# A change to a kernel

A Trainium2 kernel in Tile for eight cores. Each change is traced through the code before it is run; then its result is given, and at the end why.

## The inputs

From the reference program:

~~~python
kernel_name = 'mk_prb_d1_jaxref_r4_9699ae'
_drawn_inputs = setup_float32
def setup_float32(seed: int=0):
    np.random.seed(seed)
    _w = jnp.asarray
    def _L0_attn_setup():
        import jax, jax.numpy as jnp
        import numpy as np
        N_HEADS = 16
        D_MODEL = 256
        SEQ_LEN = 512
        BATCH = 4
        key = jax.random.key(0)
        k1, k2, k3 = jax.random.split(key, 3)
        std = 1.0 / np.sqrt(D_MODEL)
        x = jax.random.normal(k1, (BATCH, SEQ_LEN, D_MODEL), dtype=jnp.float32)
        w_qkv = std * jax.random.normal(k2, (D_MODEL, 3 * D_MODEL), dtype=jnp.float32)
        w_o = std * jax.random.normal(k3, (D_MODEL, D_MODEL), dtype=jnp.float32)
        return {'x': x, 'w_qkv': w_qkv, 'w_o': w_o}
    _L0_attn_in = _L0_attn_setup()
    def _L0_ffn_setup():
        import jax, jax.numpy as jnp
        import numpy as np
        EPS = 1e-09
        key = jax.random.key(0)
        k1, k2, k3, k4 = jax.random.split(key, 4)
        B, T, H, D, E = (2, 512, 256, 256, 8)
        x = jax.random.normal(k1, (B, T, H), dtype=jnp.float32)
        gate_w = jax.random.normal(k2, (E, H), dtype=jnp.float32) * 0.02
        gate_up_proj = jax.random.normal(k3, (E, H, 2 * D), dtype=jnp.float32) * 0.02
        down_proj = jax.random.normal(k4, (E, D, H), dtype=jnp.float32) * 0.02
        return {'x': x, 'gate_w': gate_w, 'gate_up_proj': gate_up_proj, 'down_proj': down_proj}
    _L0_ffn_in = _L0_ffn_setup()
    _d = {'L0_attn_x': _L0_attn_in['x'], 'L0_attn_w_qkv': _L0_attn_in['w_qkv'], 'L0_attn_w_o': _L0_attn_in['w_o'], 'L0_ffn_gate_w': _L0_ffn_in['gate_w'], 'L0_ffn_gate_up_proj': _L0_ffn_in['gate_up_proj'], 'L0_ffn_down_proj': _L0_ffn_in['down_proj']}
    _x0 = _d['L0_attn_x']
    _d['L0_attn_x'] = jax.random.normal(jax.random.fold_in(jax.random.key(0), 1), (4, 2048, 256), dtype=_x0.dtype)
    del _x0
    return _d
def setup_float32(seed=0):
    import zlib
    import numpy as np
    out = dict(_drawn_inputs(seed))
    spreads = {}
    factors = {'L0_ffn_gate_w': 5.39, 'L0_ffn_gate_up_proj': 4.695, 'L0_ffn_down_proj': 4.7}
    for name, (base, spread) in spreads.items():
        noise = np.random.default_rng([zlib.crc32(name.encode()), seed]).standard_normal(out[name].shape)
        drawn = base * np.exp(spread * noise) if base else spread * noise
        out[name] = jnp.asarray(drawn.astype(out[name].dtype))
    for name, factor in factors.items():
        out[name] = (out[name] * factor).astype(out[name].dtype)
    return out
def setup_inputs():
    return {k: jnp.asarray(v).astype(jnp.bfloat16) for k, v in setup_float32(0).items()}
~~~

## The kernel

This version passes the check below.

~~~python
import contextlib
import concourse.bass as bass
import concourse.tile as tile
from concourse import mybir
F32 = mybir.dt.float32
BF = mybir.dt.bfloat16
AF = mybir.ActivationFunctionType
OP = mybir.AluOpType
AX = mybir.AxisListType
T = 2048
D = 256
NT = 16
OWN = 1024
E = 8
GROUPS = [list(range(8))]
CHUNKS = [(128, 128), (256, 256), (768, 256), (512, 256), (0, 128)]
NS = 23
BIG = 3.0e38
SAFE = (60.0 / 16) ** 4
def input_shard_spec():
    return {"L0_attn_x": (("core_a", "core_b"), None, None)}
def chunk_steps(c0, n):
    tiles = []
    for j in range(NT):
        q0 = max(c0, 64 * j)
        if c0 + n > q0:
            tiles.append((j, q0, c0 + n - q0))
    if c0 == 0:
        steps = []
        for g2 in range(2):
            off, cur = 0, []
            for g in (2 * g2, 2 * g2 + 1):
                for (j, q0, w) in tiles:
                    cur.append((g, j, q0, w, off))
                    off += w
            steps.append(dict(c0=c0, n=n, items=cur, used=off, late=[], ends=[2 * g2, 2 * g2 + 1]))
        return steps
    shared = tiles[-2] if n == 256 else None
    bins, cur, off = [], [], 0
    for (j, q0, w) in [t for t in tiles if t is not shared]:
        if off + w > 512:
            bins.append((cur, off))
            cur, off = [], 0
        cur.append((j, q0, w, off))
        off += w
    bins.append((cur, off))
    bins = bins[:1] + bins[-1:] + bins[1:-1] if len(bins) > 2 else bins
    steps = []
    for g in range(4):
        for bi, (items, used) in enumerate(bins):
            last = bi == len(bins) - 1
            steps.append(dict(c0=c0, n=n, items=[(g, *it) for it in items], used=used, late=[], ends=[]))
        if shared and g == 0:
            j, q0, w = shared
            steps.append(dict(c0=c0, n=n, items=[(k, j, q0, w, 128 * k) for k in range(4)], used=512, late=[], ends=[], shared=True))
        if shared:
            j, q0, w = shared
            steps[-1]["late"] = [(g, j, q0, w, 128 * g)]
        steps[-1]["ends"] = [g]
    return steps
def kernel(tc, ins, outs):
    nc = tc.nc
    x, wqkv, wo = ins["L0_attn_x"], ins["L0_attn_w_qkv"], ins["L0_attn_w_o"]
    gw, wgu, wdn = ins["L0_ffn_gate_w"], ins["L0_ffn_gate_up_proj"], ins["L0_ffn_down_proj"]
    out = outs[0]
    ET = mybir.EngineType
    I32, U32 = mybir.dt.int32, mybir.dt.uint32
    RV, G, A, T_ = nc.vector, nc.gpsimd, nc.scalar, nc.tensor
    chain = []
    class Dripping:
        def __getattr__(self, name):
            f = getattr(RV, name)
            def call(*a, **k):
                r = f(*a, **k)
                for _ in range(2):
                    if chain:
                        chain.pop(0)()
                return r
            return call
    V = Dripping()
    pid = nc.partition_id()
    h = pid % 2
    with (
        tc.sbuf_pool(name="const", bufs=1) as cst,
        tc.sbuf_pool(name="work", bufs=2) as wk,
        tc.sbuf_pool(name="probs", bufs=3) as pp,
        tc.psum_pool(name="ring", bufs=3) as ring,
        tc.psum_pool(name="one", bufs=1) as one,
        tc.psum_pool(name="acc", bufs=1) as acc,
        tc.manual_schedule(engines={ET.PE, ET.Activation, ET.DVE, ET.Pool, ET.SP}),
        contextlib.ExitStack() as early_stack,
    ):
        early = early_stack.enter_context(tc.sbuf_pool(name="early", bufs=1))
        late = []
        X = early.tile([128, NT, D], BF, name="X")
        W = cst.tile([128, 2, 3 * D], BF, name="W")
        XO = cst.tile([128, 8, D], BF, name="XO")
        GW = cst.tile([8, D], BF, name="GW")
        WO = cst.tile([128, 2, D], BF, name="WO")
        WG = cst.tile([128, E, 2, 2 * D], BF, name="WG")
        WD = cst.tile([128, E, 2, D], BF, name="WD")
        xv = x[:, :, :].rearrange("o (j p two) d -> two p (o j) d", p=64, two=2)
        xo_src = x[:, :, :].rearrange("o (t p two) d -> two p (o t) d", p=128, two=2)
        wv = wqkv[:, :].rearrange("(c p) n -> p c n", p=128)
        for jc in range(4):
            for e in range(2):
                (nc.sync, nc.scalar)[e].dma_start(out=X[64 * e:64 * e + 64, 4 * jc:4 * jc + 4, :], in_=xv[e][:, 4 * jc:4 * jc + 4, :])
            if jc == 0:
                nc.sync.dma_start(out=W[:, 0, :], in_=wv[:, 0, :])
                nc.scalar.dma_start(out=W[:, 1, :], in_=wv[:, 1, :])
        nc.sync.dma_start(out=GW[:], in_=gw[:, :])
        nc.sync.dma_start(out=XO[:], in_=xo_src[bass.ds(h, 1)].rearrange("o p t d -> (o p) t d"))
        Wk = cst.tile([128, 2, 16, 32], BF, name="Wk")
        Wq = cst.tile([128, 2, 16, 32], BF, name="Wq")
        Va = cst.tile([128, NT, 16, 32], BF, name="Va")
        ones = cst.tile([128, 128], F32, name="ones")
        identf = cst.tile([128, 128], F32, name="identf")
        ident = cst.tile([128, 128], BF, name="ident")
        upper = cst.tile([128, 128], BF, name="upper")
        onesb = cst.tile([128, 128], BF, name="onesb")
        bm = cst.tile([128, 128], F32, name="bm")
        mhalf = cst.tile([128, 8], F32, name="mhalf")
        rowone = cst.tile([128, 1], F32, name="rowone")
        mask = cst.tile([128, 64], BF, name="mask")
        mwide = cst.tile([128, 65], F32, name="mwide")
        big = cst.tile([128, 65], F32, name="big")
        zt = cst.tile([128, D], BF, name="zt")
        tw = cst.tile([128, 8, E], F32, name="tw")
        thr = cst.tile([1, NS], F32, name="thr")
        junk = cst.tile([128, 512], BF, name="junk")
        V.memset(junk[:], 0.0)
        warm = cst.tile([1, 1], F32, name="warm")
        V.memset(warm[:], 0.0)
        A.activation(warm[:], warm[:], AF.Exp)
        G.memset(ones[:], 1.0)
        G.affine_select(out=identf[:], in_=ones[:], pattern=[[-1, 128]], compare_op=OP.is_equal, fill=0.0, base=0, channel_multiplier=1)
        G.memset(mhalf[:], -0.5)
        V.memset(Wq[:, :, :, 16:32], 0.0)
        V.memset(Wk[:, :, :, 16:32], 0.0)
        V.tensor_copy(ident[:], identf[:])
        V.reduce_sum(rowone[:], identf[:].rearrange("p (a b) -> p a b", b=32)[:, :, 16], axis=AX.X)
        V.memset(Va[:, 0:8, :, 16:32], 0.0)
        Wv = W[:].rearrange("p c (h n) -> p c h n", n=48)
        def consts():
            G.memset(big[:], BIG)
            for e in range(2):
                G.affine_select(out=mwide[64 * e:64 * e + 64, :], in_=big[64 * e:64 * e + 64, :], pattern=[[1, 65]], compare_op=OP.is_ge, fill=0.0, base=-1, channel_multiplier=-1)
            G.tensor_copy(mask[0:64, :], mwide[0:64, 1:65])
            G.tensor_copy(mask[64:128, :], mwide[64:128, bass.ds(h, 64)])
            G.memset(zt[:], 0.0)
            nc.sync.dma_start(out=xg[:, :].rearrange("(i p) d -> p i d", p=128), in_=zt[:].unsqueeze(1).broadcast_to([128, NS, D]))
        def consts2():
            G.memset(onesb[:], 1.0)
            G.affine_select(out=upper[:], in_=onesb[:], pattern=[[1, 128]], compare_op=OP.is_gt, fill=0.0, base=0, channel_multiplier=-1)
            for e in range(E):
                G.memset(tw[:, :, e:e + 1], float(E - e))
            for i in range(NS):
                G.memset(thr[:, i:i + 1], 128.0 * i)
            G.memset(bm[:], 0.0)
            for i in range(4):
                G.memset(bm[32 * i:32 * i + 32, 32 * i:32 * i + 32], 1.0)
        xg = nc.dram_tensor("xg_slots", [NS * 128, D], BF, kind="Internal")
        yg = nc.dram_tensor("yg_slots", [NS * 128, D], BF, kind="Internal")
        def weights():
            nc.sync.dma_start(out=WO[:], in_=wo[:, :].rearrange("(c p) n -> p c n", p=128))
            for e2 in range(4):
                for e in (2 * e2, 2 * e2 + 1):
                    nc.sync.dma_start(out=WG[:, e], in_=wgu[e].rearrange("(c p) n -> p c n", p=128))
                nc.sync.dma_start(out=WD[:, 2 * e2:2 * e2 + 2], in_=wdn[2 * e2:2 * e2 + 2].rearrange("e (c p) n -> p e c n", p=128))
        st = cst.tile([128, NT, 6], F32, name="st")
        mv = cst.tile([128, NT, 2], F32, name="mv")
        rstd = cst.tile([128, NT], F32, name="rstd")
        nmr = cst.tile([128, NT], F32, name="nmr")
        XT = cst.tile([128, 2, T], BF, name="XT")
        xs = XT[:].rearrange("p c (j e q) -> p c j e q", e=2, q=64)
        def stats(js):
            for j in js:
                V.bn_stats(st[:, j, :], X[:, j, :])
            for j in js:
                V.bn_aggr(mv[:, j, :], st[:, j, :])
        def rst(q):
            qq = slice(4 * q, 4 * q + 4)
            V.tensor_scalar(rstd[:, qq], mv[:, qq, 1], 1e-5, None, op0=OP.add)
            G.tensor_tensor(rstd[:, qq], rstd[:, qq], mhalf[:, 0:4], op=OP.pow)
        XNs = {}
        def apply(q, engs):
            qq = slice(4 * q, 4 * q + 4)
            XN = XNs[q] = early.tile([128, 4, D], BF, name=f"XN{q % 2}")
            if "act" in engs:
                V.scalar_tensor_tensor(nmr[:, qq], mv[:, qq, 0], -1.0, rstd[:, qq], op0=OP.mult, op1=OP.mult)
            for k in range(4):
                j = 4 * q + k
                if engs[k] == "act":
                    A.activation(XN[:, k, :], X[:, j, :], AF.Identity, bias=nmr[:, j:j + 1], scale=rstd[:, j:j + 1])
                else:
                    eng = V if engs[k] == "dve" else G
                    eng.tensor_scalar(XN[:, k, :], X[:, j, :], mv[:, j, 0:1], rstd[:, j:j + 1], op0=OP.subtract, op1=OP.mult)
        def transp(q, engs=("dve",)):
            pt = one.tile([128, 2, 512], BF, name="M")
            for k in range(4):
                for c in range(2):
                    T_.transpose(pt[:, c, 128 * k:128 * k + 128], XNs[q][:, k, 128 * c:128 * c + 128], ident[:])
            if engs == ("act",):
                A.copy(XT[:, :, 512 * q:512 * q + 512], pt[:])
            else:
                V.tensor_copy(XT[:, :, 512 * q:512 * q + 512], pt[:])
        def transp2(q):
            for c in range(2):
                pt = ring.tile([128, 2, 512], BF, name="S")
                for k in range(4):
                    T_.transpose(pt[:, 0, 128 * k:128 * k + 128], XNs[q][:, k, 128 * c:128 * c + 128], ident[:])
                if c:
                    A.copy(XT[:, c, 512 * q:512 * q + 512], pt[:, 0, :])
                else:
                    V.tensor_copy(XT[:, c, 512 * q:512 * q + 512], pt[:, 0, :])
        def warm_pe(n):
            pt = ring.tile([128, 2, 512], F32, name="S")
            for _ in range(n):
                T_.matmul(pt[:, 0, :], junk[:, 0:128], junk[:], start=True, stop=True)
        KTa = cst.tile([128, 4, T], BF, name="KT")
        QTa = cst.tile([128, 4, OWN], BF, name="QT")
        KT = [KTa[:, g, :] for g in range(4)]
        QT = [QTa[:, g, :] for g in range(4)]
        def kq(g, q, eng="dve", split=False):
            ps = ring.tile([128, 2, 512], F32, name="S")
            pq = one.tile([128, 256], F32, name="M") if split else ps[:, 1, 0:256]
            for c in range(2):
                T_.matmul(ps[:, 0, :], Wk[:, c, 4 * g:4 * g + 4, :].rearrange("p a b -> p (a b)"),
                          XT[:, c, 512 * q:512 * q + 512], start=(c == 0), stop=(c == 1))
            for c in range(2):
                T_.matmul(pq[:, 0:256].rearrange("p (j q) -> p j q", q=64), Wq[:, c, 4 * g:4 * g + 4, :].rearrange("p a b -> p (a b)"),
                          xs[:, c, 4 * q:4 * q + 4, bass.ds(h, 1), :].rearrange("p j o q -> p j (o q)"), start=(c == 0), stop=(c == 1))
            if eng == "act":
                A.activation(KT[g][:, 512 * q:512 * q + 512], ps[:, 0, :], AF.Identity, bias=rowone[:])
            else:
                V.tensor_scalar(KT[g][:, 512 * q:512 * q + 512], ps[:, 0, :], rowone[:], None, op0=OP.add)
            if eng == "act" and not split:
                A.copy(QT[g][:, 256 * q:256 * q + 256], pq[:, 0:256])
            else:
                V.tensor_copy(QT[g][:, 256 * q:256 * q + 256], pq[:, 0:256])
        def proj_v(q, eng="dve"):
            ps = ring.tile([128, 4, D], F32, name="S")
            for k in range(4):
                for c in range(2):
                    T_.matmul(ps[:, k, :].rearrange("p (h n) -> p h n", n=16), XT[:, c, 128 * (4 * q + k):128 * (4 * q + k) + 128], Wv[:, c, :, 32:48], start=(c == 0), stop=(c == 1))
            o = Va[:, 4 * q:4 * q + 4, :, 0:16]
            i_ = ps[:].rearrange("p k (h n) -> p k h n", n=16)
            if eng == "act":
                A.copy(o, i_)
            else:
                V.tensor_copy(o, i_)
        flag = cst.tile([1, 1], I32, name="flag")
        gram = {}
        done = set()
        def grams(which):
            w = (Wq, Wk)[which]
            ps = one.tile([128, 4, 128], F32, name="M")
            for g in range(4):
                for c in range(2):
                    wg = w[:, c, 4 * g:4 * g + 4, :].rearrange("p a b -> p (a b)")
                    T_.matmul(ps[:, g, :], wg, wg, start=(c == 0), stop=(c == 1))
            gram[which] = early.tile([128, 4, 128], BF, name=f"gram{which}")
            V.tensor_tensor(gram[which][:], ps[:], bm[:].unsqueeze(1).broadcast_to([128, 4, 128]), op=OP.mult)
        def bound(part):
            if part == 0:
                ps = one.tile([128, 4, 128], F32, name="M")
                for g in range(4):
                    T_.matmul(ps[:, g, :], gram[0][:, g, :], gram[1][:, g, :], start=True, stop=True)
                gram[2] = early.tile([128, 4, 128], BF, name="gram2")
                gram[3] = early.tile([128, 4], F32, name="gram3")
                for g in range(4):
                    A.activation(gram[2][:, g, :], ps[:, g, :], AF.Square, accum_out=gram[3][:, g:g + 1])
            elif part == 1:
                ps = one.tile([128, 4], F32, name="M")
                T_.matmul(ps[:], bm[:], gram[3][:], start=True, stop=True)
                V.tensor_scalar(gram[3][:], ps[:], SAFE, None, op0=OP.is_le)
            else:
                ps = one.tile([128, 4], F32, name="M")
                T_.matmul(ps[:], ones[:], gram[3][:], start=True, stop=True)
                fl = wk.tile([1, 1], F32, name="fl")
                V.reduce_sum(fl[:], ps[0:1, :], axis=AX.X)
                V.tensor_scalar(flag[:], fl[:], 511.5, None, op0=OP.is_lt)
        GWT = cst.tile([128, 2, E], BF, name="GWT")
        XOT = early.tile([128, 2, OWN], BF, name="XOT")
        XNO = early.tile([128, 8, D], BF, name="XNO")
        so = cst.tile([128, 8, 6], F32, name="so")
        mo = cst.tile([128, 8, 2], F32, name="mo")
        ro = cst.tile([128, 8], F32, name="ro")
        sh = [128, 8, E]
        L, ta, ex, sel1, sel2 = (cst.tile(sh, F32, name=f"rt{i}") for i in range(5))
        lg = cst.tile([128, 9, E], F32, name="lg")
        s1 = cst.tile([128, 8], F32, name="s1")
        s2 = cst.tile([128, 8], F32, name="s2")
        w12 = cst.tile([128, 2, 8], F32, name="w12")
        idx = cst.tile([128, 2, 8], U32, name="idx")
        selb = cst.tile(sh, BF, name="selb")
        cum = cst.tile([128, 9, E], F32, name="cum")
        off = cst.tile([128, E + 1], F32, name="off")
        cnt = cst.tile([128, E], I32, name="cnt")
        cmp = cst.tile([1, NS, E], F32, name="cmp")
        texf = cst.tile([1, NS], F32, name="texf")
        tex = cst.tile([1, NS], I32, name="tex")
        tt = V.tensor_tensor
        rt_ = RV.tensor_tensor
        pc = cst.tile([128, 2, 64], F32, name="pc")
        bc = lambda a: a.unsqueeze(2).broadcast_to(sh)
        sd = nc.dram_tensor("own_st", [2, 64, NT, 3], F32, kind="Internal")
        xd = nc.dram_tensor("own_xn", [2, 64, NT, D], BF, kind="Internal")
        def own_stats():
            nc.sync.dma_start(out=sd[:, :, :, 0:2].rearrange("e p t s -> (e p) t s"), in_=mv[:])
            nc.sync.dma_start(out=sd[:, :, :, 2].rearrange("e p t -> (e p) t"), in_=rstd[:])
            for e in range(2):
                v = sd[bass.ds(h, 1)].rearrange("o p (t two) s -> two (o p) t s", two=2)[e]
                nc.sync.dma_start(out=mo[64 * e:64 * e + 64, :, :], in_=v[:, :, 0:2])
                nc.sync.dma_start(out=ro[64 * e:64 * e + 64, :], in_=v[:, :, 2])
        def own_rows(q):
            nc.sync.dma_start(out=xd[:, :, 4 * q:4 * q + 4, :].rearrange("e p t d -> (e p) t d"), in_=XNs[q][:])
            for e in range(2):
                nc.sync.dma_start(out=XNO[64 * e:64 * e + 64, 2 * q:2 * q + 2, :], in_=xd[bass.ds(h, 1), :, 4 * q:4 * q + 4, :].rearrange("o p (t two) d -> two (o p) t d", two=2)[e])
        def router_t(t2):
            if t2 == 0:
                pg = one.tile([128, 2, E], BF, name="M")
                for c in range(2):
                    T_.transpose(pg[:, c, :], GW[:, 128 * c:128 * c + 128], ident[0:8, 0:8])
                V.tensor_copy(GWT[:], pg[:])
            pt = one.tile([128, 2, 512], BF, name="M")
            for c in range(2):
                for k in range(4):
                    T_.transpose(pt[:, c, 128 * k:128 * k + 128], XO[:, 4 * t2 + k, 128 * c:128 * c + 128], ident[:])
            V.tensor_copy(XOT[:, :, 512 * t2:512 * t2 + 512], pt[:])
        def router_logits():
            pl = one.tile([128, 9, E], F32, name="M")
            for c in range(2):
                T_.matmul(pl[:, 8, :], onesb[:], GWT[:, c, :], start=(c == 0), stop=(c == 1))
            for t in range(8):
                for c in range(2):
                    T_.matmul(pl[:, t, :], XOT[:, c, 128 * t:128 * t + 128], GWT[:, c, :], start=(c == 0), stop=(c == 1))
            RV.tensor_copy(lg[:], pl[:])
            C = lambda f, *a, **k: chain.append(lambda: f(*a, **k))
            C(rt_, ta[:], lg[:, 8:9, :].broadcast_to(sh), mo[:, :, 0:1].broadcast_to(sh), op=OP.mult)
            C(rt_, L[:], lg[:, 0:8, :], ta[:], op=OP.subtract)
            C(rt_, L[:], L[:], bc(ro[:]), op=OP.mult)
            C(RV.tensor_reduce, out=s1[:], in_=L[:], axis=AX.X, op=OP.max)
            C(rt_, ex[:], L[:], bc(s1[:]), op=OP.subtract)
            for k in range(2):
                sk = (sel1, sel2)[k]
                if k:
                    C(RV.scalar_tensor_tensor, L[:], sel1[:], -3e38, L[:], op0=OP.mult, op1=OP.add)
                    C(RV.tensor_reduce, out=s1[:], in_=L[:], axis=AX.X, op=OP.max)
                C(rt_, ta[:], L[:], bc(s1[:]), op=OP.is_equal)
                C(rt_, ta[:], ta[:], tw[:], op=OP.mult)
                C(RV.tensor_reduce, out=s1[:], in_=ta[:], axis=AX.X, op=OP.max)
                C(rt_, sk[:], ta[:], bc(s1[:]), op=OP.is_equal)
            C(rt_, selb[:], sel1[:], sel2[:], op=OP.add)
            C(done.add, "rlc")
        def router_slots():
            pl = one.tile([128, 2, 64], F32, name="M")
            sb = selb[:].rearrange("p t e -> p (t e)")
            T_.matmul(pl[:, 0, :], upper[:], sb, start=True, stop=True)
            T_.matmul(pl[:, 1, :], onesb[:], sb, start=True, stop=True)
            RV.tensor_copy(pc[:], pl[:])
            C = lambda f, *a, **k: chain.append(lambda: f(*a, **k))
            tot = pc[:, 1, :].rearrange("p (t e) -> p t e", e=E)
            RV.memset(cum[:, 0, :], 0.0)
            RV.memset(off[:], 0.0)
            for t in range(8):
                C(rt_, cum[:, t + 1, :], cum[:, t, :], tot[:, t, :], op=OP.add)
            C(RV.tensor_scalar, cnt[:], cum[:, 8, :], 127.0, None, op0=OP.add)
            C(RV.tensor_scalar, cnt[:], cnt[:], -128, None, op0=OP.bitwise_and)
            C(RV.tensor_copy, off[:, 1:E + 1], cnt[:])
            for e in range(1, E):
                C(rt_, off[:, e + 1:e + 2], off[:, e:e + 1], off[:, e + 1:e + 2], op=OP.add)
            C(rt_, ta[:], pc[:, 0, :].rearrange("p (t e) -> p t e", e=E), cum[:, 0:8, :], op=OP.add)
            C(rt_, ta[:], ta[:], off[:, 0:E].unsqueeze(1).broadcast_to(sh), op=OP.add)
            for k in range(2):
                C(rt_, L[:], ta[:], (sel1, sel2)[k][:], op=OP.mult)
                C(RV.tensor_reduce, out=s1[:], in_=L[:], axis=AX.X, op=OP.add)
                C(RV.tensor_copy, idx[:, k, :], s1[:])
            C(done.add, "rslc")
            C(rt_, cmp[:], thr[:].unsqueeze(2).broadcast_to([1, NS, E]), off[0:1, 1:E + 1].unsqueeze(1).broadcast_to([1, NS, E]), op=OP.is_ge)
            C(RV.tensor_reduce, out=texf[:], in_=cmp[:], axis=AX.X, op=OP.add)
            C(RV.tensor_scalar, tex[:], texf[:], 7.0, None, op0=OP.min)
            C(done.add, "tex")
        scat = []
        def scatter(t, k):
            i = G.indirect_dma_start(out=xg[:, :], out_offset=bass.IndirectOffsetOnAxis(ap=idx[:, k, t:t + 1], axis=0), in_=XNO[:, t, :], in_offset=None)
            for p in scat:
                tc.declare_no_dep(i.ins, p.ins.name, reason="slots are unique")
            scat.append(i)
        def router_weights():
            C = lambda f, *a, **k: chain.append(lambda: f(*a, **k))
            A.activation(ex[:], ex[:], AF.Exp)
            C(RV.reduce_sum, s2[:], ex[:], axis=AX.X)
            C(RV.reciprocal, s2[:], s2[:])
            C(rt_, ex[:], ex[:], bc(s2[:]), op=OP.mult)
            C(rt_, ta[:], ex[:], selb[:], op=OP.mult)
            for k in range(2):
                C(RV.reduce_sum, s2[:], ta[:], axis=AX.X)
                C(RV.tensor_scalar, s2[:], s2[:], 1e-9, None, op0=OP.add)
                C(RV.reciprocal, s2[:], s2[:])
                C(rt_, ta[:], ta[:], bc(s2[:]), op=OP.mult)
            for k in range(2):
                C(rt_, L[:], ta[:], (sel1, sel2)[k][:], op=OP.mult)
                C(RV.tensor_reduce, out=s1[:], in_=L[:], axis=AX.X, op=OP.add)
                C(RV.tensor_scalar, w12[:, k, :], s1[:], 0.5, None, op0=OP.mult)
            C(done.add, "rwc")
        FA = cst.tile([128, 8, D], F32, name="FA")
        Ys = []
        xgt, hts = {}, {}
        xgs = {}
        def xg_load(b):
            n = min(4, NS - 4 * b)
            xgs[b] = wk.tile([128, 4, D], BF, name="xgs")
            i = nc.sync.dma_start(out=xgs[b][:, 0:n, :], in_=xg[512 * b:512 * b + 128 * n, :].rearrange("(i p) d -> p i d", p=128))
            for p in scat:
                tc.add_manual_dep(i.ins, p.ins.name, mybir.DependencyInfo(mybir.DependencyClass.Sync, mybir.DependencyReason.DATA), reason="slots written")
        def moe_t(b):
            n = min(4, NS - 4 * b)
            pt = one.tile([128, 2, 512], BF, name="M")
            for k in range(n):
                for c in range(2):
                    T_.transpose(pt[:, c, 128 * k:128 * k + 128], xgs[b][:, k, 128 * c:128 * c + 128], ident[:])
            xgt[b] = wk.tile([128, 2, 512], BF, name="xgt")
            V.tensor_copy(xgt[b][:, :, 0:128 * n], pt[:, :, 0:128 * n])
            hts[b] = wk.tile([128, 4, 2, 128], BF, name="ht")
        tev = {}
        def moe_up(i):
            b, k = i // 4, i % 4
            tev[i] = nc.values_load(tex[0:1, i:i + 1], engines={ET.PE}, min_val=0, max_val=E - 1, skip_runtime_bounds_check_because="a count clamped to 7 by the min above")
            ps = one.tile([128, 4, 128], F32, name="M")
            for gu in range(2):
                for m in range(2):
                    for c in range(2):
                        T_.matmul(ps[:, 2 * gu + m, :], WG[:, bass.ds(tev[i], 1), c, 256 * gu + 128 * m:256 * gu + 128 * m + 128].rearrange("p o n -> p (o n)"),
                                  xgt[b][:, c, 128 * k:128 * k + 128], start=(c == 0), stop=(c == 1))
            gu_ = gus[i] = wk.tile([128, 4, 128], BF, name="gu")
            V.tensor_copy(gu_[:], ps[:])
        gus = {}
        def moe_act(i):
            b, k = i // 4, i % 4
            th = wk.tile([128, 2, 128], BF, name="th")
            A.activation(th[:], gus[i][:, 0:2, :], AF.Tanh, scale=0.5)
            ga = wk.tile([128, 2, 128], BF, name="ga")
            V.scalar_tensor_tensor(ga[:], th[:], 1.0, gus[i][:, 0:2, :], op0=OP.add, op1=OP.mult)
            V.tensor_tensor(hts[b][:, k, :, :], ga[:], gus[i][:, 2:4, :], op=OP.mult)
        def moe_down(b):
            n = min(4, NS - 4 * b)
            ps = ring.tile([128, 4, D], F32, name="S")
            for k in range(n):
                for m in range(2):
                    T_.matmul(ps[:, k, :], hts[b][:, k, m, :], WD[:, bass.ds(tev[4 * b + k], 1), m, :].rearrange("p o n -> p (o n)"), start=(m == 0), stop=(m == 1))
            ys = wk.tile([128, 4, D], BF, name="ys")
            V.tensor_copy(ys[:, 0:n, :], ps[:, 0:n, :])
            nc.sync.dma_start(out=yg[512 * b:512 * b + 128 * n, :].rearrange("(i p) d -> p i d", p=128), in_=ys[:, 0:n, :])
        def pick(t, k):
            G.indirect_dma_start(out=Ys[0][:, k, t, :], in_=yg[:, :], in_offset=bass.IndirectOffsetOnAxis(ap=idx[:, k, t:t + 1], axis=0), out_offset=None)
        early_post = (1, 2, 3)
        def combine(t):
            base = FA[:, t, :] if t in early_post else XO[:, t, :]
            V.scalar_tensor_tensor(FA[:, t, :], Ys[0][:, 0, t, :], w12[:, 0, t:t + 1], base, op0=OP.mult, op1=OP.add)
            o = OB[:, t, :] if t in early_post else FA[:, t, :]
            V.scalar_tensor_tensor(o, Ys[0][:, 1, t, :], w12[:, 1, t:t + 1], FA[:, t, :], op0=OP.mult, op1=OP.add)
        def scores(step):
            tiles = []
            for hp in range(2):
                s = ring.tile([128, 2, 512], F32, name="S")
                for (g, j, q0, w, o) in step["items"]:
                    for i in (2 * hp, 2 * hp + 1):
                        T_.matmul(s[:, i % 2, o:o + w], KT[g][32 * i:32 * i + 32, 128 * j:128 * j + 128],
                                  QT[g][32 * i:32 * i + 32, q0:q0 + w], start=True, stop=True, tile_position=(32 * i, 0))
                tiles.append(s)
            return tiles
        def expo(s, p, hp, used):
            A.activation(p[:, 2 * hp:2 * hp + 2, 0:used], s[:, :, 0:used], AF.Exp, scale=0.0625)
        def masks(step, p):
            for (g, j, q0, w, o) in step["items"]:
                if q0 == 64 * j:
                    V.tensor_tensor(p[:, :, o:o + 64], p[:, :, o:o + 64], mask[:].unsqueeze(1).broadcast_to([128, 4, 64]), op=OP.min)
        O = acc.tile([128, 2, 256], F32, name="O")
        OU = cst.tile([128, 4, OWN], BF, name="OU")
        OB = cst.tile([128, 8, D], BF, name="OB")
        PM = {}
        def values(step, p):
            c0, n = step["c0"], step["n"]
            todo = [(p, it) for it in step["items"]]
            if "shared" in step:
                PM[0] = p
                todo = []
            todo += [(PM[0], it) for it in step["late"]]
            for x_, (pt, (g, j, q0, w, o)) in enumerate(todo):
                stop = g in step["ends"] and (x_ == len(todo) - 1 or todo[x_ + 1][1][0] != g)
                for i in range(4):
                    T_.matmul(O[32 * i:32 * i + 32, g % 2, q0 - c0:q0 - c0 + w], Va[:, j, 4 * g + i, :], pt[:, i, o:o + w],
                              start=(j == 0), stop=stop, tile_position=(0, 32 * i), skip_group_check=True)
            for g in step["ends"]:
                V.tensor_copy(OU[:, g, c0:c0 + n], O[:, g % 2, 0:n])
        pst = {}
        def post(t, part, tail=False):
            pool, nm = (ring, "S") if tail else (one, "M")
            if part == 0:
                po = pool.tile([128, 16, 32], BF, name=nm)
                for g in range(4):
                    T_.transpose(po[:, 4 * g:4 * g + 4, :].rearrange("p a b -> p (a b)"), OU[:, g, 128 * t:128 * t + 128], ident[:])
                rc = wk.tile([128, 16, 1], F32, name="rc")
                V.reciprocal(rc[:], po[:, :, 16:17])
                an = wk.tile([128, 16, 16], BF, name="an")
                tt(an[:], po[:, :, 0:16], rc[:].broadcast_to([128, 16, 16]), op=OP.mult)
                pst[t] = an
            elif part == 1:
                pt = pool.tile([128, 2, 128], BF, name=nm)
                av = pst[t][:].rearrange("p a b -> p (a b)")
                for c in range(2):
                    T_.transpose(pt[:, c, :], av[:, 128 * c:128 * c + 128], ident[:])
                at = wk.tile([128, 2, 128], BF, name="at")
                if tail:
                    A.copy(at[:], pt[:])
                else:
                    V.tensor_copy(at[:], pt[:])
                pst[t] = at
            else:
                pw = pool.tile([128, D], F32, name=nm)
                for c in range(2):
                    T_.matmul(pw[:], pst[t][:, c, :], WO[:, c, :], start=(c == 0), stop=(c == 1))
                if t in early_post:
                    tt(FA[:, t, :], pw[:], XO[:, t, :], op=OP.add)
                else:
                    tt(OB[:, t, :], pw[:], FA[:, t, :], op=OP.add)
        def gather(t0, nt):
            ev = late[0].tile([128, 8, nt * D], BF, name=f"ev{t0}")
            with tc.collective(replica_groups=GROUPS, shared_outs=[ev[:]], sems=1) as cc:
                (recv,) = cc.sems
                inc = cc.remote_dma_broadcast_einops(ev[:], OB[:, t0:t0 + nt, :].rearrange("p t d -> p (t d)"), remote_sem=recv, repeat="R p f -> S p R f")
                cc.wait_inc(recv, inc, acquire=[ev[:]])
            ov = out[:, :, :].rearrange("b (t p two) d -> b two p t d", p=128, two=2)
            for r in range(8):
                (nc.sync if r % 2 == 0 else nc.scalar if t0 == 0 else nc.sync).dma_start(out=ov[r // 2][r % 2][:, t0:t0 + nt, :], in_=ev[:, r, :].rearrange("p (t d) -> p t d", d=D))
        KS = early.tile([128, T], BF, name="KS")
        QS = early.tile([128, 512], BF, name="QS")
        VS = early.tile([128, 4, 32], BF, name="VS")
        def row_maxima():
            kb = early.tile([128, 1922], BF, name="kb")
            G.memset(kb[:], 0.0)
            G.affine_select(out=kb[:], in_=kb[:], pattern=[[-1, 1922]], compare_op=OP.is_ge, fill=-BIG, base=896, channel_multiplier=1)
            with tc.For_i(0, 8, 1) as t:
                with tc.For_i(0, 4, 1) as g:
                    RV.tensor_copy(KS[:], KTa[:, bass.ds(g, 1), :].rearrange("p o n -> p (o n)"))
                    RV.tensor_copy(QS[:, 0:128], QTa[:, bass.ds(g, 1), bass.ds(t * 128, 128)].rearrange("p o n -> p (o n)"))
                    mx = wk.tile([128, 4, 5], F32, name="mx")
                    mt = wk.tile([128, 4, 32], BF, name="mt")
                    RV.memset(mt[:], 0.0)
                    for i in range(4):
                        rows = slice(32 * i, 32 * i + 32)
                        for b in range(4):
                            ps = one.tile([128, 512], F32, name="M")
                            T_.matmul(ps[:], QS[rows, 0:128], KS[rows, 512 * b:512 * b + 512], start=True, stop=True, tile_position=(32 * i, 0))
                            pv = ps[:].rearrange("p (j e q) -> p j e q", e=2, q=64)
                            for e in range(2):
                                u0 = 896 + 256 * b - t * 128
                                if e:
                                    u0 = u0 + 1 - h
                                RV.tensor_tensor(pv[:, :, e, :], pv[:, :, e, :], kb[:, bass.ds(u0, 256)].rearrange("p (j q) -> p j q", q=64), op=OP.add)
                            RV.tensor_reduce(out=mx[:, i, b:b + 1], in_=ps[:], axis=AX.X, op=OP.max)
                    RV.tensor_reduce(out=mx[:, :, 4], in_=mx[:, :, 0:4], axis=AX.X, op=OP.max)
                    RV.tensor_scalar(mt[:, :, 16], mx[:, :, 4], -1.0, None, op0=OP.mult)
                    pt = one.tile([128, 128], BF, name="M")
                    T_.transpose(pt[:], mt[:].rearrange("p a b -> p (a b)"), ident[:])
                    qv = QTa[:, bass.ds(g, 1), bass.ds(t * 128, 128)].rearrange("p o n -> p (o n)")
                    RV.tensor_tensor(qv, qv, pt[:], op=OP.add)
        def redo():
            wd = early.tile([128, 833], BF, name="wd")
            mw = early.tile([128, 832], BF, name="mw")
            acc_ = early.tile([128, 384], F32, name="acc_")
            G.memset(wd[:], BIG)
            for e in range(2):
                G.affine_select(out=wd[64 * e:64 * e + 64, :], in_=wd[64 * e:64 * e + 64, :], pattern=[[1, 833]], compare_op=OP.is_ge, fill=0.0, base=-321, channel_multiplier=-1)
            G.tensor_copy(mw[0:64, :], wd[0:64, 1:833])
            G.tensor_copy(mw[64:128, :], wd[64:128, bass.ds(h, 832)])
            Of = O[:].rearrange("p a b -> p (a b)")[:, 0:384]
            with tc.For_i(0, 4, 1) as g:
                RV.memset(acc_[:], 0.0)
                RV.tensor_copy(QS[:], QTa[:, bass.ds(g, 1), 0:512].rearrange("p o n -> p (o n)"))
                with tc.For_i(0, 8, 1) as j:
                    RV.tensor_copy(KS[:, 0:128], KTa[:, bass.ds(g, 1), bass.ds(j * 128, 128)].rearrange("p o n -> p (o n)"))
                    RV.tensor_copy(VS[:], Va[:, bass.ds(j, 1), bass.ds(g * 4, 4), :].rearrange("p o i n -> p (o i) n"))
                    p = pp.tile([128, 4, 512], BF, name="P")
                    for hp in range(2):
                        sc = ring.tile([128, 2, 512], F32, name="S")
                        for i in (2 * hp, 2 * hp + 1):
                            T_.matmul(sc[:, i % 2, 0:384], KS[32 * i:32 * i + 32, 0:128], QS[32 * i:32 * i + 32, 128:512], start=True, stop=True, tile_position=(32 * i, 0))
                        A.activation(p[:, 2 * hp:2 * hp + 2, 0:384], sc[:, :, 0:384], AF.Exp, scale=0.0625)
                    for i in range(4):
                        RV.tensor_tensor(p[:, i, 0:384], p[:, i, 0:384], mw[:, bass.ds(448 - j * 64, 384)], op=OP.min)
                    for i in range(4):
                        T_.matmul(Of[32 * i:32 * i + 32, :], VS[:, i, :], p[:, i, 0:384], start=True, stop=True, tile_position=(0, 32 * i), skip_group_check=True)
                    RV.tensor_tensor(acc_[:], acc_[:], Of, op=OP.add)
                RV.tensor_copy(OU[:, bass.ds(g, 1), 128:512].rearrange("p o n -> p (o n)"), acc_[:])
        steps = []
        for (c0, n) in CHUNKS:
            steps += chunk_steps(c0, n)
        ns = len(steps)
        GUARD = sum(1 for s in steps if s["c0"] in (128, 256))
        A.copy(Wk[:, 0, :, 0:16], Wv[:, 0, :, 16:32])
        A.copy(Wq[:, 0, :, 0:16], Wv[:, 0, :, 0:16])
        A.copy(Wk[:, 1, :, 0:16], Wv[:, 1, :, 16:32])
        A.copy(Wq[:, 1, :, 0:16], Wv[:, 1, :, 0:16])
        stats(range(4))
        rst(0)
        stats(range(4, 6))
        warm_pe(9)
        apply(0, ("dve", "act", "dve", "act"))
        consts()
        consts2()
        stats(range(6, 8))
        rst(1)
        transp2(0)
        own_rows(0)
        apply(1, ("dve",) * 4)
        kq(0, 0, "act", True)
        V.memset(Va[:, 0:8, :, 16:17], 1.0)
        stats(range(8, 12))
        rst(2)
        F = lambda f, *a: (lambda: f(*a))
        fills = []
        def fill(kind, name, f, *reqs):
            fills.append((kind, name, f, reqs))
        def va_pads(q):
            V.memset(Va[:, 4 * q:4 * q + 4, :, 16:32], 0.0)
            V.memset(Va[:, 4 * q:4 * q + 4, :, 16:17], 1.0)
        fill("R", "k10", F(kq, 1, 0, "act"))
        fill("R", "v0", F(proj_v, 0))
        fill("M", "x1", F(transp, 1))
        fill("N", "xo1", F(own_rows, 1))
        fill("R", "k20", F(kq, 2, 0, "act"))
        fill("N", "st3", lambda: (stats(range(12, 16)), rst(3)))
        fill("R", "k30", F(kq, 3, 0, "act"))
        fill("N", "os", own_stats, "st3")
        fill("N", "a2", F(apply, 2, ("pool",) * 4))
        fill("R", "k01", F(kq, 0, 1, "act"))
        fill("R", "v1", F(proj_v, 1))
        fill("N", "w", weights)
        fill("M", "rt0", F(router_t, 0))
        fill("R", "k11", F(kq, 1, 1))
        fill("M", "rt1", F(router_t, 1))
        fill("R", "k21", F(kq, 2, 1))
        fill("N", "a3", F(apply, 3, ("pool",) * 4), "st3")
        fill("R", "k31", F(kq, 3, 1))
        fill("M", "rl", router_logits, "rt1", "os")
        fill("N", "va2", F(va_pads, 2))
        fill("M", "rsl", router_slots, "rlc")
        fill("M", "x2", F(transp, 2), "a2")
        fill("N", "xo2", F(own_rows, 2), "a2")
        fill("N", "xo3", F(own_rows, 3), "a3")
        fill("N", "sc", lambda: [scatter(t, k) for t in range(8) for k in range(2)], "rslc", "xo1", "xo2", "xo3")
        fill("M", "x3", F(transp, 3), "a3")
        for g in range(4):
            fill("R", f"k{g}2", F(kq, g, 2), "x2")
            if g == 0:
                fill("M", "gr0", F(grams, 0))
        fill("N", "va3", F(va_pads, 3))
        fill("R", "v2", F(proj_v, 2), "x2", "va2")
        fill("M", "gr1", F(grams, 1))
        for g in range(4):
            fill("R", f"k{g}3", F(kq, g, 3), "x3")
        fill("R", "v3", F(proj_v, 3), "x3", "va3")
        for i in range(3):
            fill("M", f"bd{i}", F(bound, i), "gr1" if i == 0 else f"bd{i - 1}")
        fill("N", "rw", router_weights, "tex")
        NB = (NS + 3) // 4
        for b in range(NB):
            fill("N", f"xl{b}", F(xg_load, b), "sc", "tex", *([f"t{b - 2}"] if b > 1 else []))
        for b in range(NB):
            n = min(4, NS - 4 * b)
            fill("M", f"t{b}", F(moe_t, b), f"xl{b}", "arrived")
            for k in range(n):
                fill("M", f"u{4 * b + k}", F(moe_up, 4 * b + k), f"t{b}")
                fill("A", f"a{4 * b + k}_", F(moe_act, 4 * b + k), f"u{4 * b + k}")
            if b:
                fill("R", f"d{b - 1}", F(moe_down, b - 1), f"a{4 * b - 1}_")
            if b in (1, 2, 3):
                for q in range(3):
                    fill("M", f"p{b}{q}", F(post, b, q), "guard", *([f"p{b}{q - 1}"] if q else []))
        fill("R", f"d{NB - 1}", F(moe_down, NB - 1), f"a{NS - 1}_")
        order = (1, 2, 3, 6, 7, 4, 5, 0)
        picked = {}
        for t in order:
            fill("P", f"pk{t}", F(lambda t: ([pick(t, k) for k in range(2)], picked.update({t: now[0]})), t), f"d{NB - 1}")
        for i, t in enumerate(order):
            fill("C", f"cb{t}", F(combine, t), f"here{t}", "rwc", *([f"p{t}2"] if t < 4 and t else []))
            if t == 3:
                fill("N", "g1", F(gather, 1, 3), "cb1", "cb2", "cb3")
        for t, ch in ((6, "chunk2"), (7, "chunk2"), (4, "chunk3"), (5, "chunk3")):
            for q in range(3):
                fill("M" if t != 5 else "R", f"p{t}{q}", F(post, t, q, t == 5), ch, *([f"p{t}{q - 1}"] if q else [f"cb{t}"]))
        fill("N", "g6", F(gather, 6, 2), "p62", "p72")
        fill("N", "g4", F(gather, 4, 2), "p42", "p52")
        def run(f):
            fills.remove(f)
            for r in f[3]:
                need(r)
            if f[2]:
                f[2]()
            done.add(f[1])
        def need(nm):
            while nm not in done and nm in ("rlc", "rslc", "tex", "rwc"):
                chain.pop(0)()
            if nm.startswith("here"):
                need("pk" + nm[4:])
                done.add(nm)
            if nm not in done:
                fs = [f for f in fills if f[1] == nm]
                assert fs, nm
                run(fs[0])
        def pick_fill(kind):
            for f in fills:
                if f[0] == kind and all(r in done for r in f[3]):
                    return f
        def step_needs(si):
            st_ = steps[si]
            need_ = {(g, j // 4) for (g, j, *_r) in st_["items"]} | {(g, q // 256) for (g, j, q0, w, o) in st_["items"] for q in range(q0, q0 + w, 64)}
            return [f"k{g}{q}" for g, q in sorted(need_) if (g, q) != (0, 0)]
        prs = {}
        def p_tile(si):
            shared = "shared" in steps[si]
            prs[si] = pp.tile([128, 4, 512], BF, name="PS" if shared else "P", bufs=1 if shared else 3)
            return prs[si]
        ps0 = scores(steps[0])
        p_tile(0)
        for hp in range(2):
            expo(ps0[hp], prs[0], hp, steps[0]["used"])
        def finish_masks(si):
            masks(steps[si], prs[si])
        def finish_values(si):
            for (g, j, *_r) in steps[si]["items"]:
                need(f"v{j // 4}")
            values(steps[si], prs.pop(si))
            if 3 in steps[si]["ends"]:
                done.add(f"chunk{[c for c, _n in CHUNKS].index(steps[si]['c0'])}")
        def some(*kinds):
            for kind in kinds:
                f = pick_fill(kind)
                if f:
                    run(f)
        need("k10")
        need("v0")
        age = [0]
        now = [0]
        for si in range(ns):
            now[0] = si
            nxt = si + 1 < ns
            guard = si + 1 == GUARD
            if guard:
                need("bd2")
                finish_masks(si)
                finish_values(si)
                while chain:
                    chain.pop(0)()
                fv = nc.values_load(flag[0:1, 0:1], min_val=0, max_val=1, skip_runtime_bounds_check_because="a comparison result")
                with tc.If(fv > 0, preferred_fallthrough_block=False):
                    row_maxima()
                    redo()
                done.add("guard")
            if si == GUARD + 6:
                early_stack.close()
                late.append(early_stack.enter_context(tc.sbuf_pool(name="late", bufs=1, reuse_waits="tile")))
                Ys.append(late[0].tile([128, 2, 8, D], BF, name="Y"))
            if nxt:
                for nm in step_needs(si + 1):
                    need(nm)
                s = scores(steps[si + 1])
                p = p_tile(si + 1)
                expo(s[0], p, 0, steps[si + 1]["used"])
            if not guard:
                finish_masks(si)
            some("R")
            if not guard:
                finish_values(si)
            if "sc" in done:
                age[0] += 1
                if age[0] > 10:
                    done.add("arrived")
            some("A", "M")
            if nxt:
                expo(s[1], p, 1, steps[si + 1]["used"])
            for t in [t for t, v in picked.items() if v + 5 <= si]:
                done.add(f"here{t}")
            some("N", "N", "C", "P")
            print("step", si, steps[si]["c0"], steps[si]["used"], [it[:2] for it in steps[si]["items"]], [f[1] for f in fills[:4]], len(fills))
        while fills:
            run(fills[0])
        for q in range(3):
            post(0, q, True)
        gather(0, 1)
~~~

## The check

Each version is built for the chip and then run in the instruction-level simulator with its race detector on. The run must end, and the outputs must be finite and agree with the reference within bounds. A version can fail by a data race, a semaphore race, a deadlock, NaN or inf, wrong values, a read of memory that it has not written, or a refusal by the build. The simulator fills memory that was never written with NaN and refuses most reads of bytes that still belong to an earlier tile. Tile gives a tile its slot at its first write; tiles of one tag take their slots in the order in which the code first writes them, while other ready work may be reordered; a deadlock over slots is found when the kernel is built.

## Change 1, to the kernel above

~~~diff
--- before.py
+++ after.py
@@ -416,7 +416,7 @@
                 tc.add_manual_dep(i.ins, p.ins.name, mybir.DependencyInfo(mybir.DependencyClass.Sync, mybir.DependencyReason.DATA), reason="slots written")
         def moe_t(b):
             n = min(4, NS - 4 * b)
-            pt = one.tile([128, 2, 512], BF, name="M")
+            pt = ring.tile([128, 2, 512], BF, name="S")
             for k in range(n):
                 for c in range(2):
                     T_.transpose(pt[:, c, 128 * k:128 * k + 128], xgs[b][:, k, 128 * c:128 * c + 128], ident[:])
@@ -496,7 +496,7 @@
                 V.tensor_copy(OU[:, g, c0:c0 + n], O[:, g % 2, 0:n])
         pst = {}
         def post(t, part, tail=False):
-            pool, nm = (ring, "S") if tail else (one, "M")
+            pool, nm = (one, "M") if tail is False else (ring, "S")
             if part == 0:
                 po = pool.tile([128, 16, 32], BF, name=nm)
                 for g in range(4):
@@ -670,7 +670,7 @@
             fill("N", f"xl{b}", F(xg_load, b), "sc", "tex", *([f"t{b - 2}"] if b > 1 else []))
         for b in range(NB):
             n = min(4, NS - 4 * b)
-            fill("M", f"t{b}", F(moe_t, b), f"xl{b}", "arrived")
+            fill("R", f"t{b}", F(moe_t, b), f"xl{b}", "arrived")
             for k in range(n):
                 fill("M", f"u{4 * b + k}", F(moe_up, 4 * b + k), f"t{b}")
                 fill("A", f"a{4 * b + k}_", F(moe_act, 4 * b + k), f"u{4 * b + k}")
@@ -678,7 +678,7 @@
                 fill("R", f"d{b - 1}", F(moe_down, b - 1), f"a{4 * b - 1}_")
             if b in (1, 2, 3):
                 for q in range(3):
-                    fill("M", f"p{b}{q}", F(post, b, q), "guard", *([f"p{b}{q - 1}"] if q else []))
+                    fill("R", f"p{b}{q}", F(post, b, q, None), "guard", *([f"p{b}{q - 1}"] if q else []))
         fill("R", f"d{NB - 1}", F(moe_down, NB - 1), f"a{NS - 1}_")
         order = (1, 2, 3, 6, 7, 4, 5, 0)
         picked = {}
~~~

### Trace

1. The hunks in order.
 - `moe_t`: `pt` moves from pool `one`, tag "M" (1 buffer) to pool `ring`, tag "S" (3 buffers); shape [128, 2, 512] BF, 2048 bytes per partition.
 - `post`: the pool choice becomes `(one, "M") if tail is False else (ring, "S")`; `None` now selects ring.
 - fill `t{b}`: kind "M" becomes "R".
 - fills `p{b}{q}`, b in 1..3: kind "M" becomes "R", and `None` is passed as `tail`.

2. Space. An "S" slot is sized to the largest tile of the tag: [128, 2, 512] F32 is 4096 bytes, two banks. Three slots take 6 banks, "M" takes [128, 4, 128] F32 or [128, 2, 512] BF, 2048 bytes, one bank, and O [128, 2, 256] F32 one bank: 8 of 8. The new ring tiles are at most 2048 bytes, so nothing grows. `transp2` already allocates this same BF shape under "S".

3. Values of `tail`. Three callers: `F(post, b, q, None)`, `F(post, t, q, t == 5)` and `post(0, q, True)`. `t == 5` is a Python bool, so `False is False` keeps M for t = 4, 6, 7; True gives ring. In part 1, `if tail:` with None takes `V.tensor_copy(at[:], pt[:])`, as before. `F` is `lambda f, *a`, so the fourth argument arrives. Pool and copy engine are consistent.

4. Can ring slots deadlock? The loop holds score tiles across fills. At step si: `s = scores(steps[si + 1])` writes two S tiles, `expo(s[0], ...)` reads the first; then `some("R")` writes one S tile; then `finish_values`, `some("A", "M")`, and `expo(s[1], ...)`. With three slots: s0 in slot a, s1 in b, R fill in c. The next scores can take a (released by expo of s0) and b (released by expo of s1, already issued). One R per step fits without waiting on s1. A second S tile before `expo(s[1])` would take a, freed by expo(s[0]), already issued.

5. How many S tiles may be written between `scores` and `expo(s[1])`? `some("R")` runs one R fill whose requirements are all in `done`, hence no recursion through `need`. `finish_values` calls `need(f"v{j // 4}")`, which may run one `proj_v` and its requirements. `some("A", "M")` picks M and A fills with requirements done; M fills that write S: previously none, and now fewer M fills exist. `p5q` with `t == 5` is already R. The t fill writes one S tile; post one per part. Worst case: an R plus one forced v, two tiles, slots c and a. v2 needs "x2" and "va2", which write M tiles or memsets. That holds, and t fills come only after "arrived", late.

6. Does reclassifying change who runs where? `need` before `scores` runs outside the s1 window, since s[1] of the former step has been read. `step_needs` names only k fills. Other need calls: "bd2" at the guard, "k10", "v0". At the guard, nxt is true but the guard body runs before the scores; all earlier S tiles are read by then, since `expo(s[1])` of the previous step was issued. No new S tile is live across `tc.If`, as every ring tile of t or post is evacuated inside its own function.

7. Readiness order. `d{b-1}` requires `a{4b-1}_`; moe_t(b) creates `hts[b]` and `xgt[b]`, bufs 2. moe_t(b) comes in fills ahead of `d{b-1}`. In `some("R")` the first ready R in list order runs: t0, then t1 once xl1 is done, possibly before u0..u3 have run. Could t2 run before the tiles of b=0 are consumed? Besides "sc" and "tex", xl2 requires only t0; t2 requires xl2 and "arrived". Formerly the t and u fills were both M and the first ready one in list order ran, so t1 came after u0..u3, and t2 after u4..u7.

8. Trace it. When "arrived" is set, step s: `some("A","M")` finds u0 only if t0 is done. Next step: t0 (R), u0 (M). The step after: t1 (R, if xl1 done), u1. xl2 becomes ready after t0, runs in the N fills, so t2 runs at the third step, while u3 (batch 0) runs about the fourth. The list scan reaches t2 before `d1`; `d0` lies after u4..u7 of b=1 but needs `a3_`, so it is not ready.

9. t2 then writes `xgt[2]`, `wk` bufs=2, tag "xgt": slot of `xgt[0]`. The slot's release depends on all accessors of xgt[0], including moe_up(2), moe_up(3), which are traced later in program order. `V.tensor_copy(xgt[b]...)` on DVE waits for PE matmuls of u3, issued later. u3's matmuls on PE write an M tile whose earlier reader is `V.tensor_copy(gu_[:], ps[:])` of the u before it, queued on DVE behind that blocked copy. PE further needs DVE for masks feeding `values`. DVE and PE wait on each other.

10. Could xl timing spare it? xl loads cost one N each, two per step, and "arrived" comes over 10 steps after sc, so xl0 and xl1 are surely done; xl2 follows t0 in the same step. t1, t2, t3 thus run on successive steps, against four u per batch. p10..p32 lie after t1 and d0, and before t2: they are R fills and "guard" may be done, so p10, p11, p12 run before t2, three steps; u1..u3 then pass.11. Correction to steps 8 and 9: they left out the p and d fills. Count from t0 at relative step 0, guard done: t0, t1, p10, p11, p12, then d0 (a3_ runs at 4), t2 at 6. u3 runs at 3, so xgt[0] is fully read. Next p20, p21, d1 (a7_ at 8), p22, t3 at 11, with u7 at 7. Then p30, d2, p31, p32, t4 at 16 (u11 at 11), d3, t5 at 18 (u15 at 15). For "ht", a8_ follows d0, a12_ at 13 follows d1 at 9, a16_ at 17 follows d2 at 13, a20_ follows d3. Every reader is issued before its slot is rewritten.

12. Is the guard always done by then? GUARD is 4 + 13 = 17, so it completes at si = 16. "arrived" comes 11 steps after sc; sc needs rlc, rsl and rslc, chains of about 17 and 26 closures at two per DVE call. rl runs no earlier than about step 3, so sc by step 5 is not plausible; t0 comes after the guard.

13. The posts read OU columns 128 to 511, final after the guard, and `pst` order is kept by `p{b}{q - 1}`. combine still waits on `p{t}2`. The transposes write full BF runs of even length in one bank, and `V.tensor_copy` evacuates only `0:128 * n`, written columns.

14. The forecast is a pass. The riskiest new access is t2 writing the third "xgt" tile; d0 and the three R posts ahead of it in the list delay it past u3. Ring use stays one R fill per step, closed by `some("R")`, beside the k and v fills that `need` forces. The remaining risk is a deadlock over slots if the fill order differs from the count.

Verdict before the run: it passes the check (chance of passing: 83 in 100).

### Result

The version deadlocked.

~~~text
concourse.bass_interp.DeadlockException: Deadlock detected!
Tile xgt_1691 (needed by I-1692, InstTensorCopy from kernel.py::74) is waiting for a slot of tag 'xgt' (without tag= or offset=, a tile's tag is its name) of pool 'work' (bufs=2); all of that tag's slots are held by xgt_1588, xgt_1637.
Tile M_1770 (needed by I-1771, InstMatmult from kernel.py::434) is waiting for a slot of tag 'M' (without tag= or offset=, a tile's tag is its name) of pool 'one' (bufs=1); all of that tag's slots are held by M_1710.
If the tiles on a line above must be live at the same time, raise bufs= for their tag or give some of them another tag.
Core 0, ins I-1705, InstTensorScalarPtr from kernel.py::74 deadlocked waiting for instruction I-1692, InstTensorCopy from kernel.py::74 to start in instruction I-1705
Core 0, ins I-1706, InstTensorTensor from kernel.py::74 deadlocked waiting for instruction I-1705, InstTensorScalarPtr from kernel.py::74 to complete in instruction I-1706
Core 0, ins I-1763, InstActivation from kernel.py::442 deadlocked waiting for instruction I-1720, InstTensorCopy from kernel.py::74 to complete in instruction I-1763
Core 0, ins I-1765, InstTensorScalarPtr from kernel.py::74 deadlocked waiting for instruction I-1763, InstActivation from kernel.py::442 to complete in instruction I-1765
Core 0, ins I-1766, InstTensorTensor from kernels/tile_own_a2d
~~~

## Trying a fix

Step 9 found this: xgt_1691 is t2's tile; xgt_1588 is t0's, still awaiting u3. I-1720, u2's gu copy, sits behind I-1692 and keeps M_1710 from u3's M_1770. Step 11 withdrew it, although posts need only guard, so p10 to p12 likely ran before t0. Requiring d0 orders it.

~~~diff
--- before.py
+++ after.py
@@ -671,5 +671,5 @@
         for b in range(NB):
             n = min(4, NS - 4 * b)
-            fill("R", f"t{b}", F(moe_t, b), f"xl{b}", "arrived")
+            fill("R", f"t{b}", F(moe_t, b), f"xl{b}", "arrived", *([f"d{b - 2}"] if b > 1 else []))
             for k in range(n):
                 fill("M", f"u{4 * b + k}", F(moe_up, 4 * b + k), f"t{b}")
~~~

With d{b-2} done, every up projection of batch b-2 and every reader of its ht tile is issued before the third tile is written, so both two-slot tags are safe wherever the posts fall. d{b-2} stands earlier in the list, so no cycle of requirements arises, and ready fills still write one S tile per some("R"). Space is unchanged. The remaining risk is a second slot or ordering fault that the early deadlock hid. Chance of passing: 88 in 100.

The patched version passed the check.

The run confirms that ordering t2 behind d0 removes the deadlock; it does not show where the posts ran, and the patched version was not run on a chip. The patch cures the fault with more order than `xgt` needs, for which u3 would do: t2 may no longer overtake d0. The move to "R" stays. "posts need only guard" is too wide: p11 and p12 also need the part before.

## Why change 1 failed

A slot is freed only after its tile's last access, and under the manual schedule the wait for that access never ends if the access itself depends on work queued behind the waiter, as u3 depends on I-1720 behind I-1692; the message and the code give this rule. In the passing kernel `t{b}` and `u{i}` were both kind "M", so list order put u0 to u3 before t2, although no requirement named them.

On a chip. The build stops while the instructions are being ordered, so no program exists and nothing reaches a chip.

The trace in hindsight. Steps 8 and 9 had the cycle. Steps 10 and 11 withdrew it wrongly, step 11 with "they left out the p and d fills", by placing p10 to p12 between t1 and t2. Step 10's "p10..p32 lie after t1 and d0, and before t2" is also false of the list, where p20 to p32 come after t2.

Both assumed that the posts would still be waiting when t0 ran. The first post needs only `"guard"`, while t0 needs xl0 and "arrived", and `pick_fill` passes over an unready fill. Posts that are ready may therefore be spent, at most one per step, while t0 still waits.

Step 12 made this worse: showing that the guard comes before t0 is a reason for the posts to be gone, not for them to remain. Nothing in the requirements of t2 named u3 or a fill that follows it, which should have kept the suspicion open. In the failing version d0 could not help by its place in the list, since it needs `a3_` and is passed over until then; the patched version makes t2 wait for it. Step 14 repeated the false count in "delay it past u3", and its "Ring use stays one R fill per step" concerned the wrong tag.

To carry over. When a fill moves to another kind in such a queue, list-order protection against its old neighbours is lost. Check that its requirements name the last reader of the slot it reuses, or a fill that must follow that reader, and do not count on other ready fills to delay it, since they may already have run.
